# A change to a kernel

A Trainium2 kernel in raw Bass. Each change is traced through the code before it is run; then its result is given, and at the end why.

## The inputs

From the reference program:

~~~python
kernel_name = 'mk_gps_d1_gnn_r32_877eb1'
~~~

The reference program's inputs, by name, type and shape:

~~~text
x: float32 [625, 768]
src: int32 [10625]
dst: int32 [10625]
L0_gnn_W1s: float32 [768, 768]
L0_gnn_b1s: float32 [768]
L0_gnn_W1d: float32 [768, 768]
L0_gnn_b1d: float32 [768]
L0_gnn_attn1: float32 [8, 96]
L0_gnn_ln1_w: float32 [768]
L0_gnn_ln1_b: float32 [768]
L0_gnn_Wos: float32 [768, 768]
L0_gnn_bos: float32 [768]
L0_gnn_Wod: float32 [768, 768]
L0_gnn_bod: float32 [768]
L0_gnn_attno: float32 [1, 768]
L0_gnn_lno_w: float32 [768]
L0_gnn_lno_b: float32 [768]
L0_mix_qkv_w: float32 [2304, 768]
L0_mix_qkv_b: float32 [2304]
L0_mix_proj_w: float32 [768, 768]
L0_mix_proj_b: float32 [768]
L0_mix_proj_mat: float32 [256, 64]
L0_ffn_gate_weight: float32 [8, 768]
L0_ffn_gate_bias: float32 [8]
L0_ffn_w1: float32 [8, 512, 768]
L0_ffn_w2: float32 [8, 768, 512]
L0_ffn_w3: float32 [8, 512, 768]
L0_ffn_sw1: float32 [512, 768]
L0_ffn_sw2: float32 [768, 512]
L0_ffn_sw3: float32 [512, 768]
~~~

## The kernel

This version passes the check below. Parts that the changes do not touch are left out, as marked.

~~~python
from contextlib import ExitStack
import concourse.bass as bass
from concourse import mybir
ACT = mybir.ActivationFunctionType
ALU = mybir.AluOpType
AX = mybir.AxisListType
F32 = mybir.dt.float32
F32R = mybir.dt.float32r
F16 = mybir.dt.float16
I32 = mybir.dt.int32
N = 625
P = 125
T = N // P
D = 768
KC = D // 128
HALF = D // 2
TP = 626
EDGES = 10625
EP = 128
ET = -(-EDGES // EP)
FULL = EDGES // EP
SPREAD = 12
G = 5
W = 6
CELLS = 128 * 3072
NEG_W = 1024
PARTS = ((0, 112), (112, 125))
HEADS1 = 8
DX = D + HEADS1
MH = 12
MD = 64
MF = 256
EXPERTS = 9
ROUTED = EXPERTS - 1
CAP = 128
DE_SLOTS = 8
PROJ_STEPS = 5 + 3 * T
PROJ_FROM = ET - PROJ_STEPS
TREE = N // 2
BL = CAP // 128
JOBS_MIN = -(-2 * N // CAP) // 2 * 2
JOBS = -(-((2 * N + ROUTED * (CAP - 1)) // CAP) // 2) * 2
NB = (JOBS + 2) * BL
INTER = 512
IC = INTER // 128
LN_EPS = 1e-5
NEG = -1.0e30
BIG = 1.0e30
PIECE = 1536
def build(nc, x, src, dst, W1s, b1s, W1d, b1d, attn1, ln1_w, ln1_b, Wos, bos, Wod, bod, attno, lno_w,
          lno_b, qkv_wT, qk_bcols, v_brow, proj_wT, proj_b, proj_matT, gate_wT, gate_bias, moe_w, out):
    ctx = ExitStack()
    with ctx:
        def sem(name):
            return ctx.enter_context(nc.semaphore(name))
        def sb(name, shape, dt, stack=ctx):
            return stack.enter_context(nc.sbuf_tensor(name, shape, dt))
        def zone(tensors):
            with ExitStack() as here:
                return [sb(name, shape, dt, here) for name, shape, dt in tensors]
        def dram(name, shape, dt=F32):
            return nc.dram_tensor(name, shape, dt, kind="Internal").ap()
        WL = [DX, D + 1]
        table_src = [dram(f"table_src{l}", (N, WL[l])) for l in range(2)]
        table_dst = [dram(f"table_dst{l}", (N + 1, WL[l])) for l in range(2)]
        HL = [HEADS1, 1]
# ... lines 67 to 122 left out
        before = sb("before", [P, T + 1, 8], F32)
# ... lines 124 to 128 left out
        counts, rows = zone([("counts", [P, T, N], F32), ("rows", [128, 4, D], F32)])
# ... lines 130 to 154 left out
        ring_s, ring_d, hot_s, hot_d = zone([
            ("ring_s", [EP, G, DX], F32), ("ring_d", [EP, G, DX], F32),
            ("hot_s", [EP, G, TP], F16), ("hot_d", [EP, G, TP], F16)])
        _, mix_w, pmt, v_row, mix_out, mix_qp = zone([
            ("under_ring", [P, 2 * G * DX], F32), ("mix_w", [128, 2, KC, 3 * 128], F32),
            ("pmt", [128, MF], F32), ("v_row", [1, D], F32), ("mix_out", [P, T, MH, MD + 1], F32),
            ("mix_qp", [128, 2, 2, N], F32)])
# ... lines 162 to 179 left out
        ps = ctx.enter_context(nc.psum_tensor("ps", [128, 8, 512], F32))
# ... lines 181 to 196 left out
        gathered = [sem(f"gathered{j}") for j in range(G)]
        ext_ready, att_scaled = sem("ext_ready"), sem("att_scaled")
        z_ready, mul_ready = [sem(f"z_ready{l}") for l in range(2)], [sem(f"mul_ready{l}") for l in range(2)]
        sum_ready = sem("sum_ready")
        edge_done = [sem(f"edge_done{l}") for l in range(2)]
        scattered = [sem(f"scattered{w}") for w in range(W)]
        hot_square, hot_d_ready = sem("hot_square"), sem("hot_d_ready")
        hot_ready, hot_used, counts_ready = sem("hot_ready"), sem("hot_used"), sem("counts_ready")
# ... lines 205 to 227 left out
        landed = sem("landed")
        gather_i_ready, scatter_i_ready = sem("gather_i_ready"), sem("scatter_i_ready")
        xg_loaded, ht_full = sem("xg_loaded"), sem("ht_full")
        tg_full, tg_hi, tg_lo, w1_used = sem("tg_full"), sem("tg_hi"), sem("tg_lo"), sem("w1_used")
        y_loaded = [sem(f"y_loaded{t}") for t in range(T)]
        sum_done = sem("sum_done")
        up_hi, up_lo, w2_hi, w2_lo = (sem(n) for n in ("up_hi", "up_lo", "w2_hi", "w2_lo"))
        up_full, silu_done, hid_f, hid_hi, hid_lo = (sem(n) for n in
            ("up_full", "silu_done", "hid_f", "hid_hi", "hid_lo"))
        down_full, down_used = sem("down_full"), sem("down_used")
        out_stored = sem("out_stored")
        step = sem("step")
        astep = sem("astep")
        def pt_psum(u):
            return ps[0:P, 2 * (u % 2):2 * (u % 2) + 2, :].rearrange("p a b -> p (a b)")[:, 512 - 4 * P:512 + P]
        def tr_psum(n, t):
            if n == 0:
                b = 2 * ((t + 2) % 4)
            elif n == 1:
                b = 6
            else:
                b = (0 if n == 3 else 4) + 2 * (t % 2)
            return (ps[:, b:b + 2, :].rearrange("p a b -> p (a b)")[:, 512 - 4 * P:512 + 2 * P]
                    .rearrange("p (k n) -> p k n", k=KC))
        def first(g):
            return isinstance(g, int) and g == 0
        def jobs(eng, start, body, finish):
            start()
            for g in range(2):
                body(g)
            with eng.Fori(1, JOBS_MIN // 2) as m:
                for parity in range(2):
                    body(2 * m + parity)
            eng.wait_ge(jobs_ready, 1)
            count = eng.value_load(jobs_i[0:1, 0:1], min_val=JOBS_MIN, max_val=JOBS)
            with eng.Fori(JOBS_MIN // 2, JOBS // 2) as m:
                for parity in range(2):
# ... lines 265 to 267 left out
        def tg_psum():
            return (ps[:, 2:4, :].rearrange("p a b -> p (a b)")[:, 1024 - D:1024]
                    .rearrange("p (k n) -> p k n", k=KC))
        HT_BANK, DOWN_BANKS = 4, (5, 6)
        def down_bank(u):
            return u if u < 8 else u - 6
        def ln_count(n, t):
            return n * T + t + 1 if n < 2 else 2 * T + 2 * t + (n - 2) + 1
        block = ctx.enter_context(nc.Block())
        TABLE = 16 * len(PARTS) * T
# ... lines 278 to 280 left out
        def scatters(l, t):
            return 16 * (l * len(range(t % W, ET, W)) + t // W + 1)
        def gathers(l, t):
            return 32 * (l * len(range(t % G, ET, G)) + t // G + 1)
        weights = [W1s, W1d, Wos, Wod, proj_wT]
        half_of = [(w, h) for w in weights for h in range(2)]
        PT_SLOTS = 4
        AGG_LAG, COPY_LAG, NORM_LAG, ELU_LAG, OUT_LAG = 2, 3, 4, 5, 6
        def row(v):
            return v.rearrange("(a d) -> a d", a=1).to_broadcast([128, D])
        @block.sync
        def _(sp):
# ... lines 293 to 295 left out
            def load_rows(slot, v, name):
                sp.dma_start(rows[:, slot, :], row(v)).then_inc(rows_loaded[name], 16)
            def load_half(q):
                if q >= 2:
                    sp.wait_ge(w_lo, q - 1)
                w, h = half_of[q]
                sp.dma_start(wraw[q][:, :, :], w.rearrange("(k p) n -> p k n", p=128)
                             [:, :, h * HALF:(h + 1) * HALF]).then_inc(raw_loaded[q % 2], 16)
# ... lines 304 to 318 left out
            def store_table(l, n):
                table, rows_of, written = ((table_src[l], fs, src_written[l]), (table_dst[l], fd_stage, dst_written[l]))[n]
                for t in range(T):
                    sp.wait_ge(mm_used, 20 * l + 10 * n + 5 + t + 1)
                    sp.wait_ge(ext_ready, (2 * l + n) * T + t + 1)
                    for a, b in PARTS:
                        sp.dma_start(table[t * P + a:t * P + b, :], rows_of[a:b, t, 0:WL[l]]).then_inc(written, 16)
                    if n == 1 and t == 0:
                        sp.dma_start(table[N:N + 1, :], rows_of[0:1, 0, 0:WL[l]]).then_inc(written, 16)
# ... lines 328 to 351 left out
            def load_gat2():
                sp.wait_ge(ln_done, 2 * T)
                load_rows(1, bod, 'gat2d')
# ... lines 355 to 360 left out
            sp.wait_ge(w_lo, 8)
            sp.dma_start(pmt[0:MD, :], proj_matT).then_inc(mixc_loaded, 16)
            sp.dma_start(pmt[MD:128, :], proj_matT).then_inc(mixc_loaded, 16)
            sp.dma_start(v_row[:, :], v_brow).then_inc(mixc_loaded, 16)
            qkv_pairs = qkv_wT.rearrange("(k p) (s r m) -> r p k s m", p=128, s=3, m=128)
# ... lines 366 to 385 left out
            def load_piece(e, q, slot):
                sp.dma_start(raws[slot], moe_w[bass.ds(e, 1) if not isinstance(e, int) else slice(e, e + 1), q, :, :]
                             .rearrange("a p n -> (a p) n")).then_inc(eraw_loaded[slot], 16)
            def store_xf():
                for t in range(T):
                    sp.wait_ge(ln_done, 2 * T + t + 1)
                    for a, b in PARTS:
                        sp.dma_start(xf_rows[t * P + a:t * P + b, :], xf[a:b, t, :]).then_inc(xf_stored, 16)
# ... lines 394 to 416 left out
            def load_job(g):
                load_pieces(g + 1, range(4))
                load_pieces(g, (4, 5))
# ... lines 420 to 459 left out
                def gather_src(t):
                    j = t % G
                    pool.indirect_dma_start(
                        out=ring_s[:, j, 0:WL[l]], out_offset=None, in_=table_src[l],
                        in_offset=bass.IndirectOffsetOnAxis(ap=src_i[:, t:t + 1], axis=0)).then_inc(gathered[j], 16)
                def gather_dst(t):
                    j = t % G
                    pool.indirect_dma_start(
                        out=ring_d[:, j, 0:WL[l]], out_offset=None, in_=table_dst[l],
                        in_offset=bass.IndirectOffsetOnAxis(ap=dst_i[:, t:t + 1], axis=0)).then_inc(gathered[j], 16)
                def scatter(t):
                    pool.indirect_dma_start(
                        out=dense_logits[l], out_offset=bass.IndirectOffsetOnAxis(ap=cell_i[:, t:t + 1], axis=0),
                        in_=logits[:, t, 0:HL[l]], in_offset=None).then_inc(scattered[t % W], 16)
# ... lines 474 to 493 left out
            def gather_tokens(g):
                block = slice(g, g + 1) if isinstance(g, int) else bass.ds(g, 1)
                pool.tensor_copy(gather_i[:, :], lst[:, block, 0]).then_inc(gather_i_ready, 1)
                pool.wait_ge(gather_i_ready, g + 1)
                pool.sem_inc(pool_turn, 1)
                pool.indirect_dma_start(
                    out=xg[:, :], out_offset=None, in_=xf_rows,
                    in_offset=bass.IndirectOffsetOnAxis(ap=gather_i[:, 0:1], axis=0)).then_inc(xg_loaded, 16)
            def scatter_rows(g):
                if not first(g):
                    pool.wait_ge(landed, 16 * g)
                pool.tensor_copy(scatter_i[:, :], lst[:, bass.ds(g, 1), 1]).then_inc(scatter_i_ready, 1)
                pool.wait_ge(scatter_i_ready, g + 1)
                pool.wait_ge(down_used, 2 * g + 12)
                pool.sem_inc(pool_turn, 1)
                pool.indirect_dma_start(
                    out=y_rows, out_offset=bass.IndirectOffsetOnAxis(ap=scatter_i[:, 0:1], axis=0),
                    in_=y_sb[:, :], in_offset=None).then_inc(landed, 16)
            def start():
                pool.wait_ge(list_ready, 1)
                pool.wait_ge(xf_stored, 16 * len(PARTS) * T)
                gather_tokens(0)
                pool.wait_ge(tg_full, 1)
                gather_tokens(1)
            def body(g):
                pool.wait_ge(tg_full, g + 2)
                gather_tokens(g + 2)
                if not first(g):
                    scatter_rows(g - 1)
            def finish(last):
                scatter_rows(last)
                pool.wait_ge(xg_loaded, 16 * last + 48)
            jobs(pool, start, body, finish)
        @block.scalar
        def _(act):
            ticks = [0]
            def after(ins):
                ticks[0] += 1
                ins.then_inc(astep, 1)
                act.wait_ge(astep, ticks[0])
            def ln_sqrt(n, t):
                act.wait_ge(ln_var, ln_count(n, t))
                act.activation(std[:, t:t + 1], mv[:, t, 1:2], ACT.Sqrt, bias=eps_ln[0:P, :]).then_inc(ln_std, 1)
            def transposed_hi(n, t):
                cols = slice(t * P, (t + 1) * P)
                act.wait_ge(tr_full, n * T + t + 1)
                if n == 0:
                    act.copy(xt_v[:, :, cols], tr_psum(n, t))
                act.copy(at[:, 0, :, cols], tr_psum(n, t)).then_inc(tr_hi, 1)
            def weights_hi(qs):
                for q in qs:
                    act.wait_ge(raw_loaded[q % 2], 16 * (q // 2 + 1))
                    if q >= 2:
                        act.wait_ge(mm_full, 5 * (q - 1))
                    act.copy(wp[q][:, 0, :, :], wraw[q][:, :, :]).then_inc(w_hi, 1)
            act.wait_ge(const_ready, 4)
            for t in range(T + 2):
# ... lines 551 to 576 left out
            def dense(l):
                H = HL[l]
                pt = dpt1 if l == 0 else dpt2
                def exps(u):
                    c, h = divmod(u, H)
                    if h == 0:
                        act.wait_ge(max_ready[l], c + 1)
                    if l == 0:
                        if u >= DE_SLOTS:
                            act.wait_ge(pt_full[l], u - DE_SLOTS + 1)
                        o, i = de[:, u % DE_SLOTS, :], dl1[c % 3][:, :].rearrange("p (s h) -> p h s", h=H)[:, h, :]
                    else:
                        o = i = dl2[:, c, :]
                    act.activation(o, i, ACT.Exp, bias=mxv[:, c, h:h + 1]).then_inc(exp_ready[l], 1)
                def copy_probs(v):
                    act.wait_ge(pt_full[l], v + 1)
                    if v >= PT_SLOTS:
                        act.wait_ge(agg_full[l], v - PT_SLOTS + 1)
                    m = v % PT_SLOTS
                    act.copy(pt[:, m * N:(m + 1) * N], pt_psum(v)).then_inc(pt_copied[l], 1)
                if l == 1:
                    for u in range(T):
# ... lines 599 to 640 left out
            def features(o, src):
                after(act.activation(o, src, ACT.Relu, scale=1.0 / 16))
                return act.activation(o, o, ACT.Copy, bias=1e-3)
            for n, (kind, r, h, i) in enumerate(MIX_STEPS):
                act.wait_ge(mix_full, n + 1)
                b, m = mix_bank(n), r % 2
                if (kind, r, h, i) == ("qp", 0, 0, 0):
                    act.wait_ge(dst_written[1], TABLE + 16)
                    act.wait_ge(filled[1], 16)
                if kind in ("q", "k"):
                    which, dstt = (0, mix_qt) if kind == "q" else (1, mix_kt)
                    c0, c1 = MIX_COLS[i]
                    last = act.activation(dstt[:, m, c0:c1], ps[:, b, 0:c1 - c0], ACT.Identity,
                                          bias=qk_bias[:, which * KC + r:which * KC + r + 1])
                elif kind == "v":
                    t0, t1 = (0, 4) if i == 0 else (4, T)
                    last = act.copy(mix_v[:, m, t0:t1, :, 0:MD],
                                    ps[0:P, b, 0:(t1 - t0) * 128].rearrange("p (t h d) -> p t h d", h=2, d=MD))
                elif kind == "kp":
                    t0, t1 = 2 * i, min(2 * i + 2, T)
                    last = features(mix_kp[:, h, t0:t1, :], ps[0:P, b, 0:(t1 - t0) * MF].rearrange("p (t m) -> p t m", m=MF))
                elif kind == "qp":
                    c0, c1 = MIX_COLS[i % 2]
                    last = features(mix_qp[:, h, i // 2, c0:c1], ps[:, b, 0:c1 - c0])
                elif kind == "kv":
                    last = act.copy(mix_kv[:, h, :, :], ps[:, b, 0:2 * (MD + 1)].rearrange("p (m d) -> p m d", m=2))
                else:
                    last = act.copy(mix_out[:, :, 2 * r + h, :], ps[0:P, b, 0:T * (MD + 1)].rearrange("p (t d) -> p t d", t=T))
                last.then_inc(mix_used, 1)
            act.wait_ge(mixo_done, T)
            weights_hi([8, 9])
            for t in range(T):
                transposed_hi(2, t)
            act.wait_ge(small_loaded, 48)
            act.copy(gate_w_hi[:, :, :], gate_w_raw[:, :, :]).then_inc(gw_hi, 1)
            def split_hi(g, qs):
                for q in qs:
                    if g is None:
                        act.wait_ge(eraw_loaded[q % 4], 16 * (q // 4 + 1))
                    else:
                        act.wait_ge(eraw_loaded[q], 16 * g + 16 * (3, 3, 2, 2, 1, 1)[q])
                    src = raws[q % 4 if g is None else q]
                    m, h = q // 2, q % 2
                    act.copy(we[:, 2 * m, h * PIECE:(h + 1) * PIECE], src).then_inc(up_hi if q < 4 else w2_hi, 1)
            dense(1)
            split_hi(None, (0, 1))
# ... lines 687 to 694 left out
            for j in range(IC):
# ... lines 696 to 701 left out
                act.wait_ge(hid_f, j + 1)
                act.copy(hid[:, 0, j, :], silu[:, j % 2, :]).then_inc(hid_hi, 1)
            def tokens_hi(g):
                act.wait_ge(tg_full, g + 1)
                act.copy(atg[:, 0, :, :], tg_psum()).then_inc(tg_hi, 1)
            def hidden_hi(g):
                act.wait_ge(ht_full, g + 1)
                act.wait_ge(down_full, 2 * g + 10)
                act.copy(hid_t[:, 0, :, :], ps[:, HT_BANK, :].rearrange("p (j n) -> p j n", j=IC)).then_inc(hid_hi, 1)
            def start():
                act.wait_ge(up_full, IC)
                split_hi(0, range(4))
                tokens_hi(0)
            def body(g):
                if not first(g):
                    hidden_hi(g - 1)
                act.wait_ge(w1_used, g + 1)
                split_hi(g + 1, (0, 1))
                act.wait_ge(up_full, g + IC + 1)
                act.wait_ge(hid_f, g + IC)
                act.activation(silu[:, 0, 0:INTER], ps[:, 0, :], ACT.Silu).then_inc(silu_done, 1)
                tokens_hi(g + 1)
                split_hi(g + 1, (2, 3))
                act.wait_ge(down_full, 2 * g + 10)
                split_hi(g, (4, 5))
            def finish(last):
                hidden_hi(last)
            jobs(act, start, body, finish)
        @block.vector
        def _(dve):
            ticks = [0]
            def after(ins):
                ticks[0] += 1
                ins.then_inc(step, 1)
                dve.wait_ge(step, ticks[0])
            def ln_stats(t, src):
                for h in range(2):
                    last = dve.bn_stats(stats[:, t, h, :], src[:, h * HALF:(h + 1) * HALF])
                after(last)
                dve.bn_aggr(mv[:, t, :], stats[:, t, :, :].rearrange("p a b -> p (a b)")).then_inc(ln_var, 1)
            def ln_rstd(n, t):
                dve.wait_ge(ln_std, ln_count(n, t))
                after(dve.reciprocal(rstd[:, t:t + 1], std[:, t:t + 1]))
            def normalise(t, src, dst):
                return dve.tensor_scalar(dst, src, mv[:, t, 0:1], rstd[:, t:t + 1], ALU.subtract, ALU.mult)
            def normalise_rows(t, v):
                after(dve.scalar_tensor_tensor(out=v, in0=v, scalar=mv[:, t, 0:1], in1=rows[0:P, 0, :],
                                               op0=ALU.subtract, op1=ALU.mult))
                return dve.scalar_tensor_tensor(out=v, in0=v, scalar=rstd[:, t:t + 1], in1=rows[0:P, 1, :],
                                                op0=ALU.mult, op1=ALU.add)
            def transposed_lo(n, t):
                cols = slice(t * P, (t + 1) * P)
                dve.wait_ge(tr_hi, n * T + t + 1)
                dve.tensor_tensor(at[:, 1, :, cols], tr_psum(n, t), at[:, 0, :, cols].bitcast(F32), ALU.subtract).then_inc(tr_lo, 1)
            def weights_lo(qs):
                for q in qs:
                    dve.wait_ge(w_hi, q + 1)
                    dve.tensor_tensor(wp[q][:, 1, :, :], wraw[q][:, :, :], wp[q][:, 0, :, :].bitcast(F32),
                                      ALU.subtract).then_inc(w_lo, 1)
            def products_out(q, dest, bias_row, name, attention=False, tiles=range(T)):
                h = q % 2
                dve.wait_ge(rows_loaded[name], 48 if name == "gat1" else 16)
                for t in tiles:
                    u = 5 * q + t
                    dve.wait_ge(mm_full, u + 1)
                    dve.tensor_tensor(dest[:, t, h * HALF:(h + 1) * HALF], ps[0:P, u % 4, 0:HALF],
                                      rows[0:P, bias_row, h * HALF:(h + 1) * HALF], ALU.add).then_inc(mm_used, 1)
                    if attention:
                        dve.wait_ge(mm_used, u + 1)
                        heads = HL[q // 4]
                        DH = D // heads
                        for a in range(heads * h // 2, heads * (h + 1) // 2):
                            part = slice(a * DH, (a + 1) * DH)
                            last = dve.tensor_tensor_reduce(elu_o_t[:, part], dest[:, t, part], rows[0:P, 2, part], 0.2, 0.0,
                                                            ALU.mult, ALU.add, dest[:, t, D + a:D + a + 1])
                        if h == 1:
                            last.then_inc(ext_ready, 1)
# ... lines 779 to 797 left out
            def edge_columns(n):
                return ps[:, 4 + n, 0:ET].rearrange("p (a b) -> p a b", a=SPREAD)
            def in_turn(v):
                return v[:, :].rearrange("p (b a) -> p a b", a=SPREAD)
# ... lines 802 to 805 left out
            after(dve.tensor_copy(in_turn(dst_i), edge_columns(1)))
            dve.tensor_scalar(dst_bias[:, :], dst_f[:, :], -0.25, None, ALU.mult)
            dve.scalar_tensor_tensor(out=cell_i[:, :], in0=dst_f[:, :], scalar=float(N), in1=src_f[:, :],
                                     op0=ALU.mult, op1=ALU.add).then_inc(idx_ready, 1)
            dve.wait_ge(dispatch_const, 2)
            dve.tensor_copy(numbers[:, :], iota_i[0:P, 0:128])
            dve.tensor_copy(token_f[:, :, :, :], token_i[:, :, :, :])
            dve.tensor_copy(empty_f[:, :], empty_i[:, :])
            weights_lo([2])
            products_out(1, fs, 0, "gat1", attention=True)
            weights_lo([3])
            products_out(2, fd_stage, 1, "gat1", attention=True)
            products_out(3, fd_stage, 1, "gat1", attention=True)
            def scale_attention(l):
                dve.wait_ge(ext_ready, (2 * l + 2) * T)
                dve.tensor_scalar(rows[:, 2, :], rows[:, 2, :], 0.8, None, ALU.mult).then_inc(att_scaled, 1)
            def edge_sum(l, t):
                j = t % G
                dve.wait_ge(gathered[j], gathers(l, t))
                dve.tensor_tensor(ring_s[:, j, 0:WL[l]], ring_s[:, j, 0:WL[l]], ring_d[:, j, 0:WL[l]], ALU.add).then_inc(z_ready[l], 1)
            def edges_first():
                def hot(t):
                    if t >= G:
                        dve.wait_ge(hot_used, t - G + 1)
                    dve.tensor_scalar(hot_s[:, t % G, :], iota_h[:, :], src_f[:, t:t + 1], None, ALU.is_equal).then_inc(hot_ready, 1)
                def weigh(t):
                    dve.wait_ge(z_ready[0], t + 1)
                    v = ring_s[:, t % G, 0:D]
                    dve.scalar_tensor_tensor(out=v, in0=v, scalar=0.0, in1=rows[:, 2, :], op0=ALU.max, op1=ALU.mult).then_inc(mul_ready[0], 1)
                def heads(t):
                    dve.wait_ge(mul_ready[0], t + 1)
                    dve.tensor_reduce(head_sum[:, t % 2, :], ring_s[:, t % G, 0:D].rearrange("p (h d) -> p h d", h=HEADS1),
                                      AX.X, ALU.add).then_inc(sum_ready, 1)
                def total(t):
                    dve.wait_ge(sum_ready, t + 1)
                    dve.tensor_tensor(logits[:, t, :], head_sum[:, t % 2, :], ring_s[:, t % G, D:DX], ALU.add).then_inc(edge_done[0], 1)
                scale_attention(0)
                hot(0)
                dve.wait_ge(att_scaled, 1)
                for t in range(ET):
                    edge_sum(0, t)
                    if t + 1 < ET:
                        hot(t + 1)
                    weigh(t)
                    if t >= 1:
                        total(t - 1)
                    heads(t)
                total(ET - 1)
            def edges_second():
                def weigh(t):
                    dve.wait_ge(z_ready[1], t + 1)
                    j = t % G
                    dve.scalar_tensor_tensor(out=ring_d[:, j, 0:D], in0=ring_s[:, j, 0:D], scalar=0.0, in1=rows[:, 2, :],
                                             op0=ALU.max, op1=ALU.mult, accum_out=head_sum[:, t % 2, 0:1]).then_inc(mul_ready[1], 1)
                def total(t):
                    dve.wait_ge(mul_ready[1], t + 1)
                    dve.tensor_tensor(logits[:, t, 0:1], head_sum[:, t % 2, 0:1], ring_s[:, t % G, D:D + 1], ALU.add).then_inc(edge_done[1], 1)
                scale_attention(1)
                dve.wait_ge(att_scaled, 2)
                for t in range(ET):
                    edge_sum(1, t)
                    if t >= 1:
                        total(t - 1)
                    weigh(t)
                    if t >= PROJ_FROM:
                        project(t - PROJ_FROM)
                total(ET - 1)
                for i in range(ET - PROJ_FROM, PROJ_STEPS):
                    project(i)
            def divide(t):
                dve.tensor_tensor(b1[:, t, :].rearrange("p (h d) -> p h d", d=MD), mix_out[:, t, :, 0:MD],
                                  mix_rden[:, t, :].unsqueeze(2).to_broadcast([P, MH, MD]), ALU.mult).then_inc(mixo_done, 1)
            def project(i):
                if i == 0:
                    dve.wait_ge(mix_used, len(MIX_STEPS))
                    dve.reciprocal(mix_rden[:, :, :], mix_out[:, :, :, MD]).then_inc(mixr_done, 1)
                    dve.wait_ge(mixr_done, 1)
                if i < 3:
# ... lines 884 to 897 left out
            def dense(l):
                H = HL[l]
                DH = D // H
                elu_o, elu_m = elu_o_t[:, :], elu_m_t[:, :]
                def maxima(c):
                    dve.wait_ge(dl_loaded[l][c], 16 * len(PARTS))
                    after(dve.tensor_reduce(mxv[:, c, 0:1], dl2[:, c:c + 1, :], AX.X, ALU.max))
                    negate(c)
                def halved(c, part):
                    v = dl1[c % 3]
                    if part == 0:
                        dve.wait_ge(dl_loaded[l][c % 3], 16 * len(PARTS) * (c // 3 + 1))
                        w = TREE * 8
                        return dve.tensor_tensor(tree[:, 0:w], v[:, 0:w], v[:, w:2 * w], ALU.max)
                    w = TREE * 8 // 2 ** part
                    return dve.tensor_tensor(tree[:, 0:w], tree[:, 0:w], tree[:, w:2 * w], ALU.max)
                def joined(c):
                    w = TREE * 8 // 8
                    after(dve.tensor_copy(tree[:, w:w + 8], dl1[c % 3][:, 2 * TREE * 8:N * 8]))
                    after(dve.tensor_reduce(mxv[:, c, :], tree[:, 0:w + 8].rearrange("p (s h) -> p h s", h=H), AX.X, ALU.max))
                    negate(c)
                def negate(c):
                    dve.tensor_scalar(mxv[:, c, 0:H], mxv[:, c, 0:H], -1.0, None, ALU.mult).then_inc(max_ready[l], 1)
                def probs(u):
                    c, h = divmod(u, H)
                    dve.wait_ge(exp_ready[l], u + 1)
                    e = de[:, u % DE_SLOTS, :] if l == 0 else dl2[:, c, :]
                    dve.tensor_tensor_reduce(e, e, counts[:, c, :], 1.0, 0.0, ALU.mult, ALU.add,
                                             den[:, c, h:h + 1]).then_inc(probs_ready[l], 1)
                if l == 0:
# ... lines 928 to 938 left out
                for u in range(H * T + OUT_LAG + 2):
# ... lines 940 to 951 left out
                    if rest == 0 and 1 <= c <= T:
# ... lines 953 to 965 left out
                        dve.scalar_tensor_tensor(out=elu_o, in0=elu_o, scalar=0.0, in1=b1[:, c, :],
                                                 op0=ALU.max, op1=ALU.add).then_inc(elu_max[l], 1)
                    c, rest = divmod(u - OUT_LAG + 1, H)
                    if rest == 0 and 1 <= c <= T:
# ... lines 970 to 984 left out
            def second():
# ... lines 986 to 990 left out
                for c in range(T + 1):
                    if c < T:
                        dve.wait_ge(agg_full[1], c + 1)
                        pv = ps[0:P, 4 + 2 * (c % 2):6 + 2 * (c % 2), 0:HALF]
                        dve.tensor_scalar(elu_m2[:, :].rearrange("p (a d) -> p a d", a=2), pv, rden[:, c, 0:1], 0.0,
                                          ALU.mult, ALU.min).then_inc(elu_min[1], 1)
                    if c >= 1:
                        o = gnn[:, c - 1, :]
# ... lines 999 to 1027 left out
            products_out(7, fd_stage, 1, "gat2d", attention=True)
            dve.memset(mix_v[:, :, :, :, MD:MD + 1], 1.0).then_inc(mix_ones, 1)
            edges_second()
            dve.wait_ge(rows_loaded["ln2"], 32)
# ... lines 1032 to 1034 left out
            def split_lo(g, qs):
                for q in qs:
                    if q < 4:
                        dve.wait_ge(up_hi, q + 1 if g is None else 4 * g + q + 5)
                    else:
                        dve.wait_ge(w2_hi, q - 3 if g is None else 2 * g + q - 1)
                    src = raws[q % 4 if g is None else q]
                    m, h = q // 2, q % 2
                    part = slice(h * PIECE, (h + 1) * PIECE)
                    dve.tensor_tensor(we[:, 2 * m + 1, part], src, we[:, 2 * m, part].bitcast(F32),
                                      ALU.subtract).then_inc(up_lo if q < 4 else w2_lo, 1)
# ... lines 1046 to 1049 left out
            def cmp(o, a, b, op):
                after(dve.tensor_tensor(o, a, b, op))
# ... lines 1052 to 1057 left out
            def ranks(score, n):
                after(dve.memset(gate_r[:, :, 0:n], 0.0))
                for i in range(n):
                    o = score[:, :, i:i + 1]
                    if i > 0:
                        dve.tensor_tensor(gate_t[:, :, 0:i], o.to_broadcast([P, T, i]), score[:, :, 0:i], ALU.is_gt)
                    if i + 1 < n:
                        dve.tensor_tensor(gate_t[:, :, i + 1:n], o.to_broadcast([P, T, n - i - 1]), score[:, :, i + 1:n], ALU.is_ge)
                    after(dve.memset(gate_t[:, :, i:i + 1], 0.0))
                    after(dve.tensor_tensor(gate_r[:, :, 0:n], gate_r[:, :, 0:n], gate_t[:, :, 0:n], ALU.add))
# ... lines 1068 to 1079 left out
            def entry(j, values, o):
                after(dve.tensor_scalar(step_f[:, :, :], gate_r[:, :, :], float(j), None, ALU.is_equal))
                after(dve.tensor_tensor(step_f[:, :, :], step_f[:, :, :], values, ALU.mult))
                after(dve.tensor_reduce(o, step_f[:, :, :], AX.X, ALU.add))
# ... lines 1084 to 1118 left out
                def of_choice(c, width):
                    return choice[:, c, :, :].rearrange("p t j -> p (t j)").unsqueeze(2).to_broadcast([P, 2 * T, width])
# ... lines 1121 to 1127 left out
            def read_list():
                dve.wait_ge(list_full, 1)
                v = ps[:, 3, 400:400 + 3 * NB].rearrange("p (b c) -> p b c", c=3)
                dve.tensor_copy(lst[:, :, 0], v[:, :, 0])
                dve.tensor_copy(lst[:, :, 2].bitcast(F32), v[:, :, 2])
                after(dve.tensor_scalar(empty_row[:, :], v[:, :, 1], 0.0, empty_f[:, 0:1], ALU.is_equal, ALU.mult))
                dve.scalar_tensor_tensor(out=lst[:, :, 1], in0=v[:, :, 1], scalar=-1.0, in1=empty_row[:, :],
                                         op0=ALU.add, op1=ALU.add).then_inc(list_ready, 1)
            dve.wait_ge(xf_stored, 16 * len(PARTS) * T)
            split_lo(None, (4, 5))
            for j in range(IC):
                a = 4 * (j % 2) + 2
                dve.wait_ge(silu_done, j + 1)
                dve.tensor_tensor(silu[:, j % 2, 0:314], silu[:, j % 2, 0:314], ps[:, a, 0:314], ALU.mult)
                dve.tensor_tensor(silu[:, j % 2, 314:TP], silu[:, j % 2, 314:TP], ps[:, a + 1, 0:312], ALU.mult).then_inc(hid_f, 1)
                dve.wait_ge(hid_hi, j + 1)
                dve.tensor_tensor(hid[:, 1, j, :], silu[:, j % 2, :], hid[:, 0, j, :].bitcast(F32),
# ... lines 1145 to 1156 left out
            def tokens_lo(g):
                dve.wait_ge(tg_hi, g + 1)
                dve.tensor_tensor(atg[:, 1, :, :], tg_psum(), atg[:, 0, :, :].bitcast(F32), ALU.subtract).then_inc(tg_lo, 1)
            def hidden_lo(g):
                dve.wait_ge(hid_hi, g + IC + 1)
                dve.tensor_tensor(hid_t[:, 1, :, :], ps[:, HT_BANK, :].rearrange("p (j n) -> p j n", j=IC),
                                  hid_t[:, 0, :, :].bitcast(F32), ALU.subtract).then_inc(hid_lo, 1)
            def weighted(g):
                if not first(g):
                    dve.wait_ge(landed, 16 * g)
                w = lst[:, bass.ds(g, 1), 2].bitcast(F32)
                for h in range(2):
                    dve.wait_ge(down_full, 2 * g + h + 11)
                    dve.tensor_scalar(y_sb[:, h * HALF:(h + 1) * HALF], ps[:, DOWN_BANKS[h], 0:HALF], w, None, ALU.mult).then_inc(down_used, 1)
            def start():
                tokens_lo(0)
            def body(g):
# ... lines 1174 to 1177 left out
                if not first(g):
                    dve.wait_ge(ht_full, g)
                dve.tensor_tensor(hid_rows[:, :], silu[:, 0, 0:INTER], ps[:, 1, :], ALU.mult).then_inc(hid_f, 1)
                tokens_lo(g + 1)
                split_lo(g + 1, (2, 3))
# ... lines 1183 to 1185 left out
            def finish(last):
                hidden_lo(last)
                weighted(last)
# ... lines 1189 to 1191 left out
                for j in range(2):
                    dve.tensor_tensor(x2[:, t, :], x2[:, t, :], y_in[:, t, j, :], ALU.add).then_inc(sum_done, 1)
                    if j == 0:
                        dve.wait_ge(sum_done, 2 * t + 1)
        @block.tensor
        def _(pe):
            def mm3(o, lt, r, start, stop):
                pe.matmul(o, lt(0), r(0), start=start, stop=False)
                pe.matmul(o, lt(0), r(1), start=False, stop=False)
                return pe.matmul(o, lt(1), r(0), start=False, stop=stop)
            def transposes(n, t, src):
                if n == 2:
                    pe.wait_ge(mixo_done, t + 1)
                else:
                    pe.wait_ge(ln_done, (n - (n == 3)) * T + t + 1)
                back = (4, 1, 2, 2)[n]
                if t >= back:
                    pe.wait_ge(tr_lo, n * T + t - back + 1)
                elif n == 1:
                    pe.wait_ge(elu_min[0], 4)
                elif n == 3:
                    pe.wait_ge(pt_copied[1], T)
                for k in range(KC):
                    last = pe.transpose(tr_psum(n, t)[:, k, :], src[:, t, k * 128:(k + 1) * 128], ident[0:P, 0:P])
                last.then_inc(tr_full, 1)
            def products(q, n, tiles=range(T)):
                pe.wait_ge(w_lo, q + 1)
                for t in tiles:
                    pe.wait_ge(tr_lo, n * T + t + 1)
                    u = 5 * q + t
                    if u >= 4:
                        pe.wait_ge(mm_used, u - 3)
                    if q >= 8:
                        for r in (3, 1):
                            pe.matmul(ps[0:P, u % 4, 0:HALF], ones_row[:, :], rows[0:1, r, (q - 8) * HALF:(q - 7) * HALF],
                                      start=r == 3, stop=False)
                    for k in range(KC):
# ... lines 1229 to 1247 left out
            def count(j, start):
                for n, (b, o, s0, s1) in enumerate(cbanks):
                    c = n % T
                    last = pe.matmul(ps[0:P, b, o:o + s1 - s0], hot_d[:, j, c * P:(c + 1) * P], hot_s[:, j, s0:s1],
                                     start=start and (n <= 5 or n == 9), stop=False, skip_group_check=True)
                last.then_inc(hot_used, 1)
# ... lines 1254 to 1257 left out
            def dense(l):
                H = HL[l]
                DH = D // H
# ... lines 1261 to 1301 left out
            pe.wait_ge(mixc_loaded, 48)
            def emptied(kind, r, h):
                pe.wait_ge(mix_used, mix_count(kind, r, h))
            for n, (kind, r, h, i) in enumerate(MIX_STEPS):
                b, m = mix_bank(n), r % 2
                before = [k for k in range(n) if mix_bank(k) == b]
                if before:
                    pe.wait_ge(mix_used, before[-1] + 1)
                hp = slice(h * MD, (h + 1) * MD)
                if kind in ("q", "k"):
                    if kind == "q":
                        pe.wait_ge(mixw_loaded[m], 48 * (r // 2 + 1))
                    s = 0 if kind == "q" else 1
                    c0, c1 = MIX_COLS[i]
                    for k in range(KC):
                        last = pe.matmul(ps[:, b, 0:c1 - c0], mix_w[:, 1 - m, k, s * 128:(s + 1) * 128], xt_v[:, k, c0:c1],
                                         start=k == 0, stop=k == KC - 1)
                elif kind == "v":
                    for x_, t in enumerate(range(4) if i == 0 else range(4, T)):
                        o = ps[0:P, b, x_ * 128:(x_ + 1) * 128]
                        pe.matmul(o, ones_row[:, :], v_row[:, r * 128:(r + 1) * 128], start=True, stop=False)
                        for k in range(KC):
                            last = pe.matmul(o, xt_v[:, k, t * P:(t + 1) * P], mix_w[:, 1 - m, k, 256:384], start=False, stop=k == KC - 1)
                elif kind == "kp":
                    emptied("k", r, 0)
                    for t in range(2 * i, min(2 * i + 2, T)):
                        last = pe.matmul(ps[0:P, b, (t % 2) * MF:(t % 2 + 1) * MF], mix_kt[hp, m, t * P:(t + 1) * P],
                                         pmt[hp, :], start=True, stop=True)
                elif kind == "qp":
                    emptied("q", r, 0)
                    c0, c1 = MIX_COLS[i % 2]
                    last = pe.matmul(ps[:, b, 0:c1 - c0], pmt[hp, (i // 2) * 128:(i // 2 + 1) * 128], mix_qt[hp, m, c0:c1],
                                     start=True, stop=True)
                elif kind == "kv":
                    emptied("v", r, 0)
                    emptied("kp", r, h)
                    for f in range(2):
                        for t in range(T):
                            last = pe.matmul(ps[:, b, f * (MD + 1):(f + 1) * (MD + 1)], mix_kp[:, h, t, f * 128:(f + 1) * 128],
                                             mix_v[:, m, t, h, :], start=t == 0, stop=t == T - 1)
                else:
                    emptied("qp", r, h)
                    emptied("kv", r, h)
                    for t in range(T):
                        for f in range(2):
                            last = pe.matmul(ps[0:P, b, t * (MD + 1):(t + 1) * (MD + 1)], mix_qp[:, h, f, t * P:(t + 1) * P],
                                             mix_kv[:, h, f, :], start=f == 0, stop=f == 1)
                last.then_inc(mix_full, 1)
            for t in range(T):
                transposes(2, t, b1)
            pe.wait_ge(rows_loaded["ln2"], 32)
            pe.wait_ge(rows_loaded["proj"], 16)
            for q in (8, 9):
                products(q, 2)
            pe.wait_ge(mm_used, 50)
            dense(1)
            def gate_product(t):
                pe.wait_ge(tr_lo, 3 * T + t + 1)
                for k in range(KC):
                    last = mm3(ps[0:P, 7, t * 8:(t + 1) * 8], lambda s: at[:, s, k, t * P:(t + 1) * P],
                               lambda s: (gate_w_hi, gate_w_lo)[s][:, k, :], k == 0, k == KC - 1)
                return last
# ... lines 1364 to 1416 left out
            def transpose_tokens(g):
                pe.wait_ge(xg_loaded, 16 * g + 16)
                if not first(g):
                    pe.wait_ge(tg_lo, g)
                for k in range(KC):
                    last = pe.transpose(tg_psum()[:, k, :], xg[:, k * 128:(k + 1) * 128], ident[:, :])
                last.then_inc(tg_full, 1)
            def up(m):
                for k in range(KC):
                    last = mm3(ps[:, m, :], lambda s: atg[:, s, k, :], lambda s: w13[m][s][:, k, :], k == 0, k == KC - 1)
                return last
            def transpose_hidden(g):
                pe.wait_ge(hid_f, g + IC + 1)
                for j in range(IC):
                    last = pe.transpose(ps[:, HT_BANK, j * 128:(j + 1) * 128], hid_rows[:, j * 128:(j + 1) * 128], ident[:, :])
                last.then_inc(ht_full, 1)
            def down(g):
                pe.wait_ge(w2_lo, 2 * g + 4)
                pe.wait_ge(hid_lo, g + IC + 1)
                pe.wait_ge(down_used, 2 * g + 10)
                for h in range(2):
                    for k in range(IC):
                        last = mm3(ps[:, DOWN_BANKS[h], 0:HALF], lambda s: hid_t[:, s, k, :],
                                   lambda s: w2v[s][:, k, h * HALF:(h + 1) * HALF], k == 0, k == IC - 1)
                    last.then_inc(down_full, 1)
            def start():
                pe.wait_ge(down_used, 10)
                transpose_tokens(0)
            def body(g):
                pe.wait_ge(up_lo, 4 * g + 6)
                pe.wait_ge(tg_lo, g + 1)
                pe.wait_ge(hid_f, g + IC)
                up(0).then_inc(w1_used, 1)
                if not first(g):
                    transpose_hidden(g - 1)
                pe.wait_ge(up_lo, 4 * g + 8)
                up(1).then_inc(up_full, 1)
                transpose_tokens(g + 1)
                if not first(g):
                    down(g - 1)
            def finish(last):
                transpose_hidden(last)
                down(last)
            jobs(pe, start, body, finish)
def mixer_steps():
    def feed(kind, r):
        return [(kind, r, 0, i) for i in range(2)] if r < KC else []
    def features(r, h):
        return [("kp", r, h, i) for i in range(3)] + [("qp", r, h, i) for i in range(4)]
    steps = feed("q", 0) + feed("k", 0) + feed("v", 0)
    for r in range(KC):
        steps += (features(r, 0) + feed("q", r + 1) + [("kv", r, 0, 0)] + features(r, 1) + feed("k", r + 1)
                  + [("num", r, 0, 0), ("kv", r, 1, 0)] + feed("v", r + 1) + [("num", r, 1, 0)])
    return steps
MIX_STEPS = mixer_steps()
MIX_COLS = ((0, 313), (313, N))
def mix_count(kind, r, h):
    return 1 + max(n for n, s in enumerate(MIX_STEPS) if s[:3] == (kind, r, h))
def mix_bank(n):
    kind, _, h, _ = MIX_STEPS[n]
    if kind == "kv":
        return 4 + h
    if kind == "num":
        return 6 + h
    return sum(s[0] not in ("kv", "num") for s in MIX_STEPS[:n]) % 4
_ORDER = ['x', 'src', 'dst', 'W1s', 'b1s', 'W1d', 'b1d', 'attn1', 'ln1_w', 'ln1_b', 'Wos', 'bos', 'Wod', 'bod',
          'attno', 'lno_w', 'lno_b', 'qkv_wT', 'qk_bcols', 'v_brow', 'proj_wT', 'proj_b', 'proj_matT', 'gate_wT',
          'gate_bias', 'moe_w']
def lay_out(inputs):
    import numpy as np
    a = {k: np.asarray(v) for k, v in inputs.items()}
    g = {k: a['L0_gnn_' + k] for k in ('W1s', 'b1s', 'W1d', 'b1d', 'ln1_w', 'ln1_b', 'Wos', 'bos', 'Wod', 'bod', 'lno_w', 'lno_b')}
    g['attn1'] = a['L0_gnn_attn1'].reshape(-1)
    g['attno'] = a['L0_gnn_attno'].reshape(-1)
    g['x'], g['src'], g['dst'] = a['x'], a['src'], a['dst']
    g['qkv_wT'] = a['L0_mix_qkv_w'].T
    g['qk_bcols'] = a['L0_mix_qkv_b'][:2 * D].reshape(2 * KC, 128).T
    g['v_brow'] = a['L0_mix_qkv_b'][2 * D:].reshape(1, D)
    g['proj_wT'] = a['L0_mix_proj_w'].T
# ... lines 1496 to 1499 left out
    def pieces(w, chunks):
        e, o, i = w.shape
        t = w.transpose(0, 2, 1).reshape(e, 2, chunks // 2, 128, o)
        return t.transpose(0, 1, 3, 2, 4).reshape(e, 2, 128, PIECE)
# ... lines 1504 to 1507 left out
def kernel(**inputs):
# ... lines 1509 to 1515 left out
    for name in _ORDER:
        v = laid[name]
        arrays[f"in_{name}_dram"] = v
        args[name] = nc.dram_tensor(f"in_{name}_dram", v.shape, _mybir.dt.from_np(v.dtype), kind="ExternalInput").ap()
    args['out'] = nc.dram_tensor("out_0_dram", (N, D), _mybir.dt.from_np(_np.dtype('float32')), kind="ExternalOutput").ap()
# ... lines 1521 to 1524 left out
~~~

## The check

Each version is built for the chip and then run in the instruction-level simulator with its race detector on. The run must end, and the outputs must be finite and agree with the reference within bounds. A version can fail by a data race, a semaphore race, a deadlock, NaN or inf, wrong values, a read of memory that it has not written, or a refusal by the build. The simulator fills memory that was never written with NaN and refuses most reads of bytes that still belong to an earlier tile. The race detector takes semaphore waits and drains, with what follows from them, as order. Queue order serves between TensorE's matmuls and transposes, except in the row-tile case below; on another engine it does not order a compute instruction's write after an earlier compute instruction's read, whatever the distance. It also counts as data races, when nothing orders them, two engines on one PSUM bank and 32-partition quadrant, reads included; two matmuls from different row tiles of one tiling mode into one bank and quadrant; and two Pool instructions in which different Q7 cores both read or both write the same 16 partitions, the cores being counted from each operand's start partition. A wait on an engine's compute instruction covers its earlier compute instructions. Most reads of SBUF or PSUM bytes last written under another tensor's name are refused, padding included.

## Change 1, to the kernel above

~~~diff
--- before.py
+++ after.py
@@ -240,13 +240,14 @@
         astep = sem("astep")
         def pt_psum(u):
             return ps[0:P, 2 * (u % 2):2 * (u % 2) + 2, :].rearrange("p a b -> p (a b)")[:, 512 - 4 * P:512 + P]
+        att_ps = ps[:, 6:8, :].rearrange("p a b -> p (a b)")[:, 1024 - D:1024]
         def tr_psum(n, t):
             if n == 0:
                 b = 2 * ((t + 2) % 4)
             elif n == 1:
                 b = 6
             else:
-                b = (0 if n == 3 else 4) + 2 * (t % 2)
+                b = 2 * (t % 2) if n == 3 else 4
             return (ps[:, b:b + 2, :].rearrange("p a b -> p (a b)")[:, 512 - 4 * P:512 + 2 * P]
                     .rearrange("p (k n) -> p k n", k=KC))
         def first(g):
@@ -665,7 +666,7 @@
                 elif kind == "kv":
                     last = act.copy(mix_kv[:, h, :, :], ps[:, b, 0:2 * (MD + 1)].rearrange("p (m d) -> p m d", m=2))
                 else:
-                    last = act.copy(mix_out[:, :, 2 * r + h, :], ps[0:P, b, 0:T * (MD + 1)].rearrange("p (t d) -> p t d", t=T))
+                    last = act.copy(mix_out[:, :, 2 * r + h, :], ps[0:P, b, NUM_AT:NUM_AT + T * (MD + 1)].rearrange("p (t d) -> p t d", t=T))
                 last.then_inc(mix_used, 1)
             act.wait_ge(mixo_done, T)
             weights_hi([8, 9])
@@ -818,7 +819,7 @@
             products_out(3, fd_stage, 1, "gat1", attention=True)
             def scale_attention(l):
                 dve.wait_ge(ext_ready, (2 * l + 2) * T)
-                dve.tensor_scalar(rows[:, 2, :], rows[:, 2, :], 0.8, None, ALU.mult).then_inc(att_scaled, 1)
+                dve.tensor_scalar(att_ps, rows[:, 2, :], 0.8, None, ALU.mult).then_inc(att_scaled, 1)
             def edge_sum(l, t):
                 j = t % G
                 dve.wait_ge(gathered[j], gathers(l, t))
@@ -831,7 +832,7 @@
                 def weigh(t):
                     dve.wait_ge(z_ready[0], t + 1)
                     v = ring_s[:, t % G, 0:D]
-                    dve.scalar_tensor_tensor(out=v, in0=v, scalar=0.0, in1=rows[:, 2, :], op0=ALU.max, op1=ALU.mult).then_inc(mul_ready[0], 1)
+                    dve.scalar_tensor_tensor(out=v, in0=v, scalar=0.0, in1=att_ps, op0=ALU.max, op1=ALU.mult).then_inc(mul_ready[0], 1)
                 def heads(t):
                     dve.wait_ge(mul_ready[0], t + 1)
                     dve.tensor_reduce(head_sum[:, t % 2, :], ring_s[:, t % G, 0:D].rearrange("p (h d) -> p h d", h=HEADS1),
@@ -855,7 +856,7 @@
                 def weigh(t):
                     dve.wait_ge(z_ready[1], t + 1)
                     j = t % G
-                    dve.scalar_tensor_tensor(out=ring_d[:, j, 0:D], in0=ring_s[:, j, 0:D], scalar=0.0, in1=rows[:, 2, :],
+                    dve.scalar_tensor_tensor(out=ring_d[:, j, 0:D], in0=ring_s[:, j, 0:D], scalar=0.0, in1=att_ps,
                                              op0=ALU.max, op1=ALU.mult, accum_out=head_sum[:, t % 2, 0:1]).then_inc(mul_ready[1], 1)
                 def total(t):
                     dve.wait_ge(mul_ready[1], t + 1)
@@ -1204,7 +1205,7 @@
                     pe.wait_ge(mixo_done, t + 1)
                 else:
                     pe.wait_ge(ln_done, (n - (n == 3)) * T + t + 1)
-                back = (4, 1, 2, 2)[n]
+                back = (4, 1, 1, 2)[n]
                 if t >= back:
                     pe.wait_ge(tr_lo, n * T + t - back + 1)
                 elif n == 1:
@@ -1344,7 +1345,7 @@
                     emptied("kv", r, h)
                     for t in range(T):
                         for f in range(2):
-                            last = pe.matmul(ps[0:P, b, t * (MD + 1):(t + 1) * (MD + 1)], mix_qp[:, h, f, t * P:(t + 1) * P],
+                            last = pe.matmul(ps[0:P, b, NUM_AT + t * (MD + 1):NUM_AT + (t + 1) * (MD + 1)], mix_qp[:, h, f, t * P:(t + 1) * P],
                                              mix_kv[:, h, f, :], start=f == 0, stop=f == 1)
                 last.then_inc(mix_full, 1)
             for t in range(T):
@@ -1470,14 +1471,13 @@
     return steps
 MIX_STEPS = mixer_steps()
 MIX_COLS = ((0, 313), (313, N))
+NUM_AT = 2 * (MD + 1)
 def mix_count(kind, r, h):
     return 1 + max(n for n, s in enumerate(MIX_STEPS) if s[:3] == (kind, r, h))
 def mix_bank(n):
     kind, _, h, _ = MIX_STEPS[n]
-    if kind == "kv":
+    if kind in ("kv", "num"):
         return 4 + h
-    if kind == "num":
-        return 6 + h
     return sum(s[0] not in ("kv", "num") for s in MIX_STEPS[:n]) % 4
 _ORDER = ['x', 'src', 'dst', 'W1s', 'b1s', 'W1d', 'b1d', 'attn1', 'ln1_w', 'ln1_b', 'Wos', 'bos', 'Wod', 'bod',
           'attno', 'lno_w', 'lno_b', 'qkv_wT', 'qk_bcols', 'v_brow', 'proj_wT', 'proj_b', 'proj_matT', 'gate_wT',
~~~

### Trace

Step 1. The hunks in order.
- `att_ps` is a new view of PSUM banks 6 and 7: flat columns 256..1023, 128 partitions. That is bank 6 columns 256..511 and all of bank 7.
- `tr_psum` for n == 2 moves from banks 4-7 to banks 4-5 only.
- ACT's "num" copy reads at column offset `NUM_AT`.
- `scale_attention` writes `att_ps` instead of `rows[:, 2, :]`.
- Layer 0 `weigh` takes `in1=att_ps`.
- Layer 1 `weigh` takes `in1=att_ps`.
- `back` for n == 2 drops from 2 to 1.
- PE's "num" matmuls write at `NUM_AT`.
- `NUM_AT = 130`, and `mix_bank` puts "num" in bank 4 + h beside "kv".

Step 2. Operand legality. `scale_attention` reads SBUF and writes fp32 PSUM on VectorE. Both `weigh` forms have in0 in SBUF and in1 in PSUM, so there is one PSUM tensor input. The Trainium skill's PSUM page allows VectorE at most one tensor input from PSUM, and 4-byte writes. The flat width is 1024 - 256 = 768 = D. The operands are legal.

Step 3. Is `att_ps` written before its first read? Layer 0 issues `scale_attention(0)`, then `dve.wait_ge(att_scaled, 1)`, then the loop. Layer 1 waits for `att_scaled` 2. The raw row stays in `rows[:, 2, :]` with 128 partitions, and `att_ps` also covers 128. The write precedes the reads on both layers, closed by those waits.

Step 4. "num" beside "kv". Kv takes 2 * 65 = 130 columns, 0..129. Num takes 5 * 65 = 325 columns from 130, ending at 455 of 512. Could num's `start=f == 0` damage a live kv sum? Num calls `emptied("kv", r, h)`, so ACT has already copied kv of that h. The next kv of the same h computes `before` from `mix_bank(k) == b`, which now includes num(r, h), and waits for `mix_used` past it. For r = 0, h = 0: kv(0,0) is read, then num(0,0) is written and read, then kv(1,0) is written. For h = 1 the same holds in bank 5. ACT and PE alternate on each bank through `mix_full` and `mix_used`. This closes, including the last trip r = 5, where nothing follows but the transposes.

Step 5. Transposes n == 2. The view starts at flat column 12 of banks 4 and 5 for every t. For t = 1, `t >= back` gives a wait for `tr_lo` >= 2T + 1, which is DVE's read of tile 0; that read itself followed `tr_hi`, ACT's read. For t = 4 the wait is for 2T + 4. For t = 0 the wait is `mixo_done` >= 1, and `divide` comes after `dve.wait_ge(mix_used, len(MIX_STEPS))`, so ACT has read all of num. Single buffering is covered by the new `back`.

Step 6. Layer 1 edges and banks 6-7. While `edges_second` runs, the mixer uses banks 0-3 for feeds and features and 4-5 for kv and num. The n == 2 transposes use 4-5, and the q = 8, 9 products use u % 4. PE's `dense(1)` starts after `mm_used` reaches 50, hence near the end of projection. In the loop, `weigh(t)` is issued before `project(t - PROJ_FROM)`. With ET = 84 and PROJ_STEPS = 20, PROJ_FROM = 64 and the last step falls at t = 83, after the last `weigh`. The bodies of `project` and PE's `dense` are partly left out. The printed order shows no conflict here.

Step 7. Layer 0 edges. What does PE do in PSUM at the same time? `count(j, start)` multiplies `hot_d[:, j, ...]` by `hot_s[:, j, s0:s1]` into `ps[0:P, b, o:...]`, with `stop=False`, accumulating over edge tiles. `cbanks` is left out, so which bank each piece takes is not printed. Its size can be bounded: `counts` is [P, T, N], so 5 * 625 = 3125 fp32 columns per partition. Six banks hold 3072. At least seven banks are therefore needed for this accumulation.

Step 8. Do the start flags agree? `start and (n <= 5 or n == 9)` makes seven first pieces: n = 0..4, n = 5 and n = 9. That fits five 512-column pieces, four 113-column remainders sharing one bank (452 columns), and a fifth remainder in a seventh bank. Seven of eight banks are live throughout counting.

Step 9. `att_ps` occupies two banks. Seven plus two is nine, against eight. So at least one of banks 6 and 7 holds a count piece, wherever `cbanks` puts it. If that is bank 7, even the bytes overlap; if bank 6, the columns may be disjoint but the bank is shared. The count output is on partitions 0..124, touching all four quadrants, and the DVE operand also spans all four.

Step 10. Does a wait separate them? DVE runs `edge_sum(0, t)`, `hot(t + 1)` with `.then_inc(hot_ready, 1)`, then `weigh(t)`. `hot(t)` waits only for `hot_used` >= t - G + 1. At trip t = 0, `hot(1)` has no `hot_used` wait and `weigh(0)` waits only for `z_ready[0]`. At t = 40, `hot(41)` waits for `hot_used` 37, so counts of tiles 37..41 may still be running during `weigh(40)`. At t = 83 no new hot is issued and the last wait, from `hot(83)`, was for 79. Nothing in `weigh` waits for the matmuls of the current tile, and `hot_used` is the signal those matmuls raise. PE's own call lines are left out, but a PE wait for each `mul_ready[0]` would not release the first count before `weigh` on both sides either: DVE would still need a wait before the following `weigh`, and it has only the lagged one.

Step 11. The skill's PSUM page says two engines on one bank and quadrant collide even at disjoint columns. The check counts the same as a data race. If the bytes overlap too, the attention row would also be corrupted, but the unordered access is met first.

Step 12. Weighing. The mixer moves and the single-buffered transposes hold by their waits. The layer 0 use of `att_ps` cannot fit beside seven count banks, and `weigh` is not ordered against `count`. The forecast is a data race on PSUM bank 6 or 7 early in the first edge loop; wrong values rank second.

Verdict before the run: it fails with a data race (chance of passing: 5 in 100).

### Result

The version failed with a data race.

~~~text
PsumBankConflict: PSUM bank conflict (core 0): DVE READ(ps) and the earlier PE WRITE(ps) both use PSUM bank 6, partitions 0-31, and nothing orders them: the earlier instruction is PE instruction #402 and engine DVE is only synchronized with PE instructions through #392.
Prior Instruction I-7501 :  PE Matmult out=[dt.float32@ps_set+3072:[[4096, 125], [1, 113]]] in=[dt.float16@hot_s_set+512:[[3130, 128], [1, 113]], dt.float16@hot_d_set+500:[[3130, 128], [1, 125]]] start_tensor_calc=True stop_tensor_calc=False tile_size=(128, 128) tile_position=(0, 0)  update:S[hot_used]++1
Current Instruction I-4448 : DVE TensorScalarPtr wait:S[z_ready0]>=1 out=[dt.float32@ring_s_set:[[3880, 128], [1, 768]]] in=[dt.float32@ring_s_set:[[3880, 128], [1, 768]], 0, dt.float32@ps_set+3328:[[4096, 128], [1, 768]]] op0=AluOpType.max reverse0=False op1=AluOpType.mult reverse1=False apply_transpose=False is_tensor_scalar_addr=False is_scalar_tensor_tensor=True is_tensor_tensor_scan=False negate_second_output=False  update:S[mul_ready0]++1
~~~

## Trying a fix

Step 10, on the bank count of steps 7 to 9, found this: layer 0 `weigh` (DVE, `wait:S[z_ready0]>=1`) reads `att_ps` in bank 6 while a 113-column `count` matmul, PE #402, writes there; DVE is ordered only through #392.

~~~diff
--- before.py
+++ after.py
@@ -820,5 +820,5 @@
             def scale_attention(l):
                 dve.wait_ge(ext_ready, (2 * l + 2) * T)
-                dve.tensor_scalar(att_ps, rows[:, 2, :], 0.8, None, ALU.mult).then_inc(att_scaled, 1)
+                dve.tensor_scalar(rows[:, 2, :] if l == 0 else att_ps, rows[:, 2, :], 0.8, None, ALU.mult).then_inc(att_scaled, 1)
             def edge_sum(l, t):
                 j = t % G
@@ -833,5 +833,5 @@
                     dve.wait_ge(z_ready[0], t + 1)
                     v = ring_s[:, t % G, 0:D]
-                    dve.scalar_tensor_tensor(out=v, in0=v, scalar=0.0, in1=att_ps, op0=ALU.max, op1=ALU.mult).then_inc(mul_ready[0], 1)
+                    dve.scalar_tensor_tensor(out=v, in0=v, scalar=0.0, in1=rows[:, 2, :], op0=ALU.max, op1=ALU.mult).then_inc(mul_ready[0], 1)
                 def heads(t):
                     dve.wait_ge(mul_ready[0], t + 1)
~~~

Layer 0 scales and reads its row in SBUF as before, so it leaves banks 6 and 7 to the counts. Layer 1 keeps `att_ps`, where the printed mixer and n == 2 transposes use only banks 0 to 5 and `dense(1)` waits for `mm_used` 50, after the last `weigh`. The first run never reached layer 1, so a clash there through left-out lines remains the main risk. A pass is likely. Chance of passing: 87 in 100.

The patched version passed the check.

The pass bears out that layer 0's PSUM row was the fault, and layer 1 runs clean with its row in `att_ps`; the patched version was not run on a chip. The patch cures the fault, since DVE no longer touches banks 6 and 7 in `edges_first`. It adds no wait. It gives up the layer 0 half of the move to PSUM and keeps layer 1's row, the moved "num" and the single-buffered transposes.

## Why change 1 failed

The deciding rule, in the check's text and on the Trainium skill's PSUM page, goes by bank and quadrant, so disjoint columns do not help. Before the change the row lay in SBUF `rows[:, 2, :]`, and `weigh` touched no PSUM. The page measured such overlapping accesses as `PSUM_COLLISION` with wrong read data, so a chip would likely be harmed (not run).

The trace in hindsight. The forecast before the first run was right, and steps 7 to 10 decided it. Step 8's packing was inferred because `cbanks` is left out; the message fits it, with the fifth remainder starting in bank 6. That bears on step 9's doubt: these two accesses share no byte. Whether a count piece also lies in bank 7 is not printed. Step 10 rested on PE's unseen call lines, and the message confirms the missing order at the first `weigh`. Step 6, and the try's placing of `mm_used` 50 after the last `weigh`, rested partly on left-out bodies of `project` and `dense`; the patched version keeps layer 1's full `att_ps` and the moved mixer banks, and its pass supports steps 4 to 6.

To carry over. When a constant operand moves from SBUF into PSUM, count the banks that the other engines use over its whole lifetime, and check for an order per bank and quadrant even where the columns are disjoint.
